# Moving the second feature batch's squares and residuals from the Vector engine to GpSimd, with new hand-over semaphores

A Trainium2 kernel in raw Bass, reviewed for correctness before it was run.

## The reference

~~~python
import numpy as np
import jax
import jax.numpy as jnp
def _softmax(x, axis=-1):
    return jax.nn.softmax(x, axis=axis)
def _gelu(x):
    return jax.nn.gelu(x, approximate=True)
def _silu(x):
    return jax.nn.silu(x)
def _sigmoid(x):
    return jax.nn.sigmoid(x)
def _layernorm(x, axis=-1, eps=1e-05):
    m = jnp.mean(x, axis=axis, keepdims=True)
    v = jnp.var(x, axis=axis, keepdims=True)
    return (x - m) / jnp.sqrt(v + eps)
def _scatter_add(tgt, idx, src, axis=0):
    return tgt.at[idx].add(src)
def _segment_sum(src, seg, n):
    return jax.ops.segment_sum(src, seg, n)
kernel_name = 'mk_dlrm_tower_d1_rec_r8_78c79f'
def setup_inputs(seed: int=0):
    np.random.seed(seed)
    _w = jnp.asarray
    def _rec_inputs():
        import jax
        import jax.numpy as jnp
        _tk = jax.random.key(seed)
        dense_ctx = jax.random.normal(jax.random.fold_in(_tk, 190), (2048, 16), jnp.float32)
        ids = jnp.stack([jax.random.randint(jax.random.fold_in(_tk, 200 + f), (2048,), 0, v, jnp.int32) for f, v in enumerate([1250, 1250, 125000, 1250, 1250, 1250, 1000, 12500, 1000, 1000, 1250, 125000, 125000, 12500, 12500, 12500, 12500, 1000, 1000, 1250, 1000, 1250, 1250, 12500, 1000, 12500, 1000, 12500, 1000, 1000, 1000, 1000])], axis=1)
        tbl_0 = 0.05 * jax.random.normal(jax.random.fold_in(_tk, 500 + 0), (1250, 64), jnp.float32)
        tbl_1 = 0.05 * jax.random.normal(jax.random.fold_in(_tk, 500 + 1), (1250, 64), jnp.float32)
        tbl_2 = 0.05 * jax.random.normal(jax.random.fold_in(_tk, 500 + 2), (125000, 64), jnp.float32)
        tbl_3 = 0.05 * jax.random.normal(jax.random.fold_in(_tk, 500 + 3), (1250, 64), jnp.float32)
        tbl_4 = 0.05 * jax.random.normal(jax.random.fold_in(_tk, 500 + 4), (1250, 64), jnp.float32)
        tbl_5 = 0.05 * jax.random.normal(jax.random.fold_in(_tk, 500 + 5), (1250, 64), jnp.float32)
        tbl_6 = 0.05 * jax.random.normal(jax.random.fold_in(_tk, 500 + 6), (1000, 64), jnp.float32)
        tbl_7 = 0.05 * jax.random.normal(jax.random.fold_in(_tk, 500 + 7), (12500, 64), jnp.float32)
        tbl_8 = 0.05 * jax.random.normal(jax.random.fold_in(_tk, 500 + 8), (1000, 64), jnp.float32)
        tbl_9 = 0.05 * jax.random.normal(jax.random.fold_in(_tk, 500 + 9), (1000, 64), jnp.float32)
        tbl_10 = 0.05 * jax.random.normal(jax.random.fold_in(_tk, 500 + 10), (1250, 64), jnp.float32)
        tbl_11 = 0.05 * jax.random.normal(jax.random.fold_in(_tk, 500 + 11), (125000, 64), jnp.float32)
        tbl_12 = 0.05 * jax.random.normal(jax.random.fold_in(_tk, 500 + 12), (125000, 64), jnp.float32)
        tbl_13 = 0.05 * jax.random.normal(jax.random.fold_in(_tk, 500 + 13), (12500, 64), jnp.float32)
        tbl_14 = 0.05 * jax.random.normal(jax.random.fold_in(_tk, 500 + 14), (12500, 64), jnp.float32)
        tbl_15 = 0.05 * jax.random.normal(jax.random.fold_in(_tk, 500 + 15), (12500, 64), jnp.float32)
        tbl_16 = 0.05 * jax.random.normal(jax.random.fold_in(_tk, 500 + 16), (12500, 64), jnp.float32)
        tbl_17 = 0.05 * jax.random.normal(jax.random.fold_in(_tk, 500 + 17), (1000, 64), jnp.float32)
        tbl_18 = 0.05 * jax.random.normal(jax.random.fold_in(_tk, 500 + 18), (1000, 64), jnp.float32)
        tbl_19 = 0.05 * jax.random.normal(jax.random.fold_in(_tk, 500 + 19), (1250, 64), jnp.float32)
        tbl_20 = 0.05 * jax.random.normal(jax.random.fold_in(_tk, 500 + 20), (1000, 64), jnp.float32)
        tbl_21 = 0.05 * jax.random.normal(jax.random.fold_in(_tk, 500 + 21), (1250, 64), jnp.float32)
        tbl_22 = 0.05 * jax.random.normal(jax.random.fold_in(_tk, 500 + 22), (1250, 64), jnp.float32)
        tbl_23 = 0.05 * jax.random.normal(jax.random.fold_in(_tk, 500 + 23), (12500, 64), jnp.float32)
        tbl_24 = 0.05 * jax.random.normal(jax.random.fold_in(_tk, 500 + 24), (1000, 64), jnp.float32)
        tbl_25 = 0.05 * jax.random.normal(jax.random.fold_in(_tk, 500 + 25), (12500, 64), jnp.float32)
        tbl_26 = 0.05 * jax.random.normal(jax.random.fold_in(_tk, 500 + 26), (1000, 64), jnp.float32)
        tbl_27 = 0.05 * jax.random.normal(jax.random.fold_in(_tk, 500 + 27), (12500, 64), jnp.float32)
        tbl_28 = 0.05 * jax.random.normal(jax.random.fold_in(_tk, 500 + 28), (1000, 64), jnp.float32)
        tbl_29 = 0.05 * jax.random.normal(jax.random.fold_in(_tk, 500 + 29), (1000, 64), jnp.float32)
        tbl_30 = 0.05 * jax.random.normal(jax.random.fold_in(_tk, 500 + 30), (1000, 64), jnp.float32)
        tbl_31 = 0.05 * jax.random.normal(jax.random.fold_in(_tk, 500 + 31), (1000, 64), jnp.float32)
        _rk = jax.random.fold_in(_tk, 7)
        W_top1 = 0.0441942 * jax.random.normal(jax.random.fold_in(_tk, 801), (512, 512), jnp.float32)
        W_top2 = 0.0441942 * jax.random.normal(jax.random.fold_in(_tk, 802), (512, 256), jnp.float32)
        W_top3 = 0.0625 * jax.random.normal(jax.random.fold_in(_tk, 803), (256, 1), jnp.float32)
        b_top1 = jnp.zeros((512,), jnp.float32)
        b_top2 = jnp.zeros((256,), jnp.float32)
        return (dense_ctx, ids, tbl_0, tbl_1, tbl_2, tbl_3, tbl_4, tbl_5, tbl_6, tbl_7, tbl_8, tbl_9, tbl_10, tbl_11, tbl_12, tbl_13, tbl_14, tbl_15, tbl_16, tbl_17, tbl_18, tbl_19, tbl_20, tbl_21, tbl_22, tbl_23, tbl_24, tbl_25, tbl_26, tbl_27, tbl_28, tbl_29, tbl_30, tbl_31, W_top1, b_top1, W_top2, b_top2, W_top3)
    dense_ctx, ids, tbl_0, tbl_1, tbl_2, tbl_3, tbl_4, tbl_5, tbl_6, tbl_7, tbl_8, tbl_9, tbl_10, tbl_11, tbl_12, tbl_13, tbl_14, tbl_15, tbl_16, tbl_17, tbl_18, tbl_19, tbl_20, tbl_21, tbl_22, tbl_23, tbl_24, tbl_25, tbl_26, tbl_27, tbl_28, tbl_29, tbl_30, tbl_31, W_top1, b_top1, W_top2, b_top2, W_top3 = _rec_inputs()
    def _L0_rec_setup():
        import jax, jax.numpy as jnp
        import numpy as np
        NUM_FIELDS = 32
        BATCH = 2048
        EMBED_DIM = 64
        _pairs = np.array([(i, j) for i in range(NUM_FIELDS - 1) for j in range(i + 1, NUM_FIELDS)], dtype=np.int32)
        ROW = jnp.asarray(_pairs[:, 0])
        COL = jnp.asarray(_pairs[:, 1])
        key = jax.random.key(seed)
        x = jax.random.normal(key, (BATCH, NUM_FIELDS, EMBED_DIM), dtype=jnp.float32)
        return {'x': x}
    _L0_rec_all = _L0_rec_setup()
    _L0_rec_in = {k: v for k, v in _L0_rec_all.items() if k in ()}
    del _L0_rec_all
    return {'dense_ctx': dense_ctx, 'ids': ids, 'tbl_0': tbl_0, 'tbl_1': tbl_1, 'tbl_2': tbl_2, 'tbl_3': tbl_3, 'tbl_4': tbl_4, 'tbl_5': tbl_5, 'tbl_6': tbl_6, 'tbl_7': tbl_7, 'tbl_8': tbl_8, 'tbl_9': tbl_9, 'tbl_10': tbl_10, 'tbl_11': tbl_11, 'tbl_12': tbl_12, 'tbl_13': tbl_13, 'tbl_14': tbl_14, 'tbl_15': tbl_15, 'tbl_16': tbl_16, 'tbl_17': tbl_17, 'tbl_18': tbl_18, 'tbl_19': tbl_19, 'tbl_20': tbl_20, 'tbl_21': tbl_21, 'tbl_22': tbl_22, 'tbl_23': tbl_23, 'tbl_24': tbl_24, 'tbl_25': tbl_25, 'tbl_26': tbl_26, 'tbl_27': tbl_27, 'tbl_28': tbl_28, 'tbl_29': tbl_29, 'tbl_30': tbl_30, 'tbl_31': tbl_31, 'W_top1': W_top1, 'b_top1': b_top1, 'W_top2': W_top2, 'b_top2': b_top2, 'W_top3': W_top3}
def reference(dense_ctx, ids, tbl_0, tbl_1, tbl_2, tbl_3, tbl_4, tbl_5, tbl_6, tbl_7, tbl_8, tbl_9, tbl_10, tbl_11, tbl_12, tbl_13, tbl_14, tbl_15, tbl_16, tbl_17, tbl_18, tbl_19, tbl_20, tbl_21, tbl_22, tbl_23, tbl_24, tbl_25, tbl_26, tbl_27, tbl_28, tbl_29, tbl_30, tbl_31, W_top1, b_top1, W_top2, b_top2, W_top3):
    import jax
    import jax.numpy as jnp
    def _L0_rec_ref(x):
        import jax, jax.numpy as jnp
        import numpy as np
        NUM_FIELDS = 32
        BATCH = 2048
        EMBED_DIM = 64
        _pairs = np.array([(i, j) for i in range(NUM_FIELDS - 1) for j in range(i + 1, NUM_FIELDS)], dtype=np.int32)
        ROW = jnp.asarray(_pairs[:, 0])
        COL = jnp.asarray(_pairs[:, 1])
        s = jnp.sum(x, axis=-1)
        return s[:, ROW] * s[:, COL]
    e = jnp.stack([tbl_0[ids[:, 0]], tbl_1[ids[:, 1]], tbl_2[ids[:, 2]], tbl_3[ids[:, 3]], tbl_4[ids[:, 4]], tbl_5[ids[:, 5]], tbl_6[ids[:, 6]], tbl_7[ids[:, 7]], tbl_8[ids[:, 8]], tbl_9[ids[:, 9]], tbl_10[ids[:, 10]], tbl_11[ids[:, 11]], tbl_12[ids[:, 12]], tbl_13[ids[:, 13]], tbl_14[ids[:, 14]], tbl_15[ids[:, 15]], tbl_16[ids[:, 16]], tbl_17[ids[:, 17]], tbl_18[ids[:, 18]], tbl_19[ids[:, 19]], tbl_20[ids[:, 20]], tbl_21[ids[:, 21]], tbl_22[ids[:, 22]], tbl_23[ids[:, 23]], tbl_24[ids[:, 24]], tbl_25[ids[:, 25]], tbl_26[ids[:, 26]], tbl_27[ids[:, 27]], tbl_28[ids[:, 28]], tbl_29[ids[:, 29]], tbl_30[ids[:, 30]], tbl_31[ids[:, 31]]], axis=1)
    z = _L0_rec_ref(e)
    z = z.reshape(z.shape[0], -1)
    h = jnp.concatenate([z, dense_ctx], axis=1)
    h = jnp.maximum(h @ W_top1 + b_top1, 0.0)
    h = jnp.maximum(h @ W_top2 + b_top2, 0.0)
    y = h @ W_top3
    return y
_drawn_inputs = setup_inputs
def setup_inputs(seed=0):
    import zlib
    import numpy as np
    out = dict(_drawn_inputs(seed))
    spreads = {'b_top1': (0.0, 0.1), 'b_top2': (0.0, 0.1)}
    factors = {}
    for name, (base, spread) in spreads.items():
        noise = np.random.default_rng([zlib.crc32(name.encode()), seed]).standard_normal(out[name].shape)
        drawn = base * np.exp(spread * noise) if base else spread * noise
        out[name] = jnp.asarray(drawn.astype(out[name].dtype))
    for name, factor in factors.items():
        out[name] = (out[name] * factor).astype(out[name].dtype)
    return out
~~~

## The kernel before

This version passed the check below.

Parts that the change does not touch are left out, as marked.

~~~python
from contextlib import ExitStack
import numpy as np
import concourse.bass as bass
from concourse import mybir
F32 = mybir.dt.float32
BF16 = mybir.dt.bfloat16
I32 = mybir.dt.int32
U32 = mybir.dt.uint32
ALU = mybir.AluOpType
ACT = mybir.ActivationFunctionType
AX = mybir.AxisListType
P = 128
BATCH = 2048
D = 64
TILES = BATCH // P
GROUPS = 4
GT = TILES // GROUPS
GB = GT * P
ROWS = [1250, 1250, 125000, 1250, 1250, 1250, 1000, 12500, 1000, 1000, 1250, 125000, 125000, 12500, 12500,
        12500, 12500, 1000, 1000, 1250, 1000, 1250, 1250, 12500, 1000, 12500, 1000, 12500, 1000, 1000, 1000, 1000]
FIELDS = len(ROWS)
NMID = 5
NFIRST = 2
HOT_RING = 10
ADDED = (0, 1)
NSLOT = 5
SLOTS_OF = ((0,), (1,), (2, 3), (4, 2), (3, 0))
SMALL = sorted((f for f in range(FIELDS) if ROWS[f] < 2000), key=lambda f: -ROWS[f])
MIDDLE = [f for f in range(FIELDS) if 2000 <= ROWS[f] < 20000]
LARGE = [f for f in range(FIELDS) if ROWS[f] >= 20000]
GATHERED = LARGE + MIDDLE[NMID:]
NSMALL, NBIG = len(SMALL), len(GATHERED)
NSTREAM = NSMALL + NMID
ORDER = SMALL + GATHERED[:NFIRST] + MIDDLE[:NMID] + GATHERED[NFIRST:]
# ... lines 35 to 38 left out
HALF = P // 2
QA, QB = 20, 16
PACKS_A = -(-sum(ROWS[f] > HALF * QB for f in SMALL) // 2)
PACKS_B = -(-(NSMALL - 2 * PACKS_A) // 2)
PACKS = PACKS_A + PACKS_B
NA, NB = 2 * PACKS_A, NSMALL - 2 * PACKS_A
SROWS = PACKS_A * QA + PACKS_B * QB
CA_COLS = NA * QA
SCOLS = CA_COLS + NB * QB
SCOLS_PAD = 2 * SROWS
CHUNKS = 4
CROWS = SROWS // CHUNKS
QM = -(-12500 // P)
DH = D // 2
SLOT = QM * DH
# ... lines 54 to 56 left out
Q = [QA] * NA + [QB] * NB + [QM] * NMID
FROWS = 3 * NSTREAM + 2
FPAD = 96
ONE = 3 * NSTREAM
assert FROWS <= FPAD
FEAT_BATCHES = [(0, GT), (GT, TILES - GT)]
FEAT_BANKS = [(0, 0, GT), (1, 0, GT), (0, GT, 6), (0, GT + 6, 6), (1, GT, 6), (1, GT + 6, 6)]
FEAT_NEEDS = [1, 2, 3, 3, 4, 4]
FEAT_BESIDE = {9: (2, 3), 12: (4, 5)}
DENSE = 16
H1, H2 = 512, 256
K1 = FIELDS * (FIELDS - 1) // 2 + DENSE
EARLY = K1 // 2
KE = EARLY // P
MT1, MT2 = H1 // P, H2 // P
MAGIC = 1.5 * 2.0 ** 23
# ... lines 73 to 87 left out
L_MID, L_DIAG, L_ROWS = 13, 128, 138
# ... lines 89 to 95 left out
NI = PACKS + GT
SMALL_HOTS = GROUPS * NI
SMALL_PICKS = TILES
AHEAD = 36
PICK_RING = 4
FIRST_PICK = 10
MID_PICKS = GROUPS * NMID
SUMMED_AFTER = (3, 4, 2, 6, 8)
SPLIT_AFTER = (2, 3, 1, 4, 5)
PIECES = sum(len(x) for x in SLOTS_OF)
def hots_beside(g, m):
    n = HOT_RING
    u = g * MT1 + m
    return [j for j in range(n) if 1 + j * (MT1 * GROUPS - 4) // n == u]
def first_picks(g, m):
    j = g * MT1 + m - FIRST_PICK
    return [j] if 0 <= j < NMID else []
def late_hot(g, m):
    j = HOT_RING + g * NMID + m
    return [j] if g < GROUPS - 2 else []
def h1_columns(m):
    return [slice(0, GB)] if m < MT1 - 1 else [slice(0, GB // 2), slice(GB // 2, GB)]
TAKES_BESIDE = ((0, 1), (2,), (3,), (4,))
def h1_pieces(g, m, half):
    return (MT1 + 1) * g + m + 1 + (half if m == MT1 - 1 else 0)
def l1_done(u):
    return MT1 * (u + 1) if u < GROUPS else MT1 * GROUPS + (MT1 + MT2) * (u - GROUPS) + MT1
def dlrm_tower(nc, dense, ids, qconst, hotc, maskc, small, mids, big, w1, b1, w2, b2, w3, out):
    ctx = ExitStack()
    with ctx:
        def sb(name, shape, dt):
            return ctx.enter_context(nc.sbuf_tensor(name, shape, dt))
        def ps(name, shape, dt=F32):
            return ctx.enter_context(nc.psum_tensor(name, shape, dt))
        def sem(name):
            return ctx.enter_context(nc.semaphore(name))
        slots = sb("slots", [P, NSLOT, SLOT], F32)
        lot = sb("lot", [P, CHUNKS * SLOT], F32)
        small_sb = lot[:, :].rearrange("p (r d) -> p r d", d=D)
        h1part = lot[:, 0:MT1 * BATCH].rearrange("p (u m b) -> p u m b", u=GROUPS, m=MT1)
        h1T = lot[:, MT1 * BATCH:MT1 * BATCH + 2 * MT1 * GB].rearrange("p (u m b) -> p u m b", u=2, m=MT1)
        n_ft = TILES * FPAD // 2
        featA, featB = (slots[:, NSLOT - 1, i * n_ft:(i + 1) * n_ft].bitcast(BF16).rearrange(
            "p (t f) -> p t f", t=TILES) for i in (0, 1))
        n_id = TILES * NSTREAM
        tmp = [slots[:, NSLOT - 1, 2 * n_ft + i * n_id:2 * n_ft + (i + 1) * n_id].rearrange(
            "p (t f) -> p t f", t=TILES) for i in range(3)]
        assert 2 * n_ft + 3 * n_id <= SLOT
        tail = slots[:, :, :].rearrange("p s c -> p (s c)")[:, 0:6 * H2]
        h2 = tail[:, 0:4 * H2].rearrange("p (r t j) -> p r t j", r=2, t=2)
        b2_sb, w3_sb = tail[:, 4 * H2:5 * H2], tail[:, 5 * H2:6 * H2]
        ids_sb = sb("ids_sb", [P, TILES, FIELDS], I32)
        q_sb = sb("q_sb", [P, 2 * NSTREAM + QM], F32)
        lom = sb("lom", [P, TILES, NMID], F32)
        iota = q_sb[:, 2 * NSTREAM:2 * NSTREAM + QM]
        featAT = sb("featAT", [FPAD, BATCH], BF16)
        w2_sb = sb("w2_sb", [P, H1 // P, H2], F32)
        feat_rows = sb("feat_rows", [P, BATCH // 2], F32)
        featBT = feat_rows[0:FPAD, :].bitcast(BF16)
        hotc_sb = sb("hotc_sb", [FPAD, (PACKS + NMID) * P], BF16)
        maskc_sb = sb("maskc_sb", [FPAD, SCOLS], BF16)
        ident = sb("ident", [P, P], F32)
        identb = sb("identb", [P, P], BF16)
        sums = sb("sums", [P, SROWS], F32)
        both = sb("both", [P, 2 * SCOLS_PAD], F32)
        wide, wrest = both[:, 0:SCOLS_PAD], both[:, SCOLS_PAD:2 * SCOLS_PAD]
        wlast = sb("wlast", [P, SCOLS_PAD], BF16)
        msums = sb("msums", [P, NMID, QM], F32)
        mrest = both[:, 0:NMID * QM].rearrange("p (k q) -> p k q", k=NMID)
        assert NMID * QM <= 2 * SCOLS_PAD
        mlast = sb("mlast", [P, NMID, QM], BF16)
        def upper(x):
            return x.bitcast(BF16).rearrange("p (c h) -> p c h", h=2)[:, :, 1]
        parts = [upper(wide[:, :]), upper(wrest[:, :]), wlast[:, :]]
        mparts = [[upper(msums[:, r, :]), upper(mrest[:, r, :]), mlast[:, r, :]] for r in range(NMID)]
        n_hot = PACKS * GB // 2
        area = sb("area", [P, 2 * n_hot], F32)
        hot_at = (0, n_hot, CHUNKS * SLOT - 2 * n_hot, CHUNKS * SLOT - n_hot)
        assert hot_at[2] >= (GROUPS - 1) * MT1 * GB
        hots = [(area, area, lot, lot)[g][:, hot_at[g]:hot_at[g] + n_hot].bitcast(BF16).rearrange(
            "p (k b) -> p k b", k=PACKS) for g in range(GROUPS)]
        zE = area[:, 0:TILES * EARLY].rearrange("p (t k) -> p t k", t=TILES)
        zL = area[:, TILES * EARLY:TILES * EARLY + GT * EARLY].rearrange("p (t k) -> p t k", t=GT)
        rows = sb("rows", [P, NFIRST, TILES, D], F32)
        hotm = sb("hotm", [P, HOT_RING, GB], BF16)
        mask_z = sb("mask_z", [P, 2 * KE * GB], F32)
        masks = mask_z[:, 0:GT * SCOLS].bitcast(BF16).rearrange("p (r t c) -> p r t c", r=2, t=GT)
# ... lines 183 to 186 left out
        assert n_last <= min(BATCH // 2, GT * SCOLS)
        n_h2 = 6 * H2
        rows_last = [x.rearrange("p (f t d) -> p f t d", f=NBIG - NFIRST, t=GT) for x in [rows_a, rows_b] + [
            slots[:, :, :].rearrange("p s c -> p (s c)")[:, n_h2 + g * n_last:n_h2 + (g + 1) * n_last]
            for g in range(GROUPS - 2)]]
        assert n_h2 + (GROUPS - 2) * n_last <= NSLOT * SLOT
        unread = sb("unread", [P, 2, GT, QM], BF16)
        s = sb("s", [P, TILES, FIELDS], F32)
        dense_sb = sb("dense_sb", [P, TILES, DENSE], F32)
        zT = mask_z[:, :].rearrange("p (u c b) -> p u c b", u=2, c=KE)
        w1_sb = sb("w1_sb", [P, K1 // P, H1], F32)
        b1_sb = sb("b1_sb", [P, MT1], F32)
        y_sb = sb("y_sb", [P, TILES], F32)
        psD = ps("psD", [P, 3, 512])
        psL = ps("psL", [P, 2, 512])
        psZ = ps("psZ", [P, 1, 512])
        psH = ps("psH", [P, 2, 512])
        def pick_bank(n):
            return (psL[:, 0, :], psL[:, 1, :], psH[:, 0, :], psH[:, 1, :])[n % PICK_RING]
        def out_bank(g, m, t):
            if (g, m, t) == (GROUPS - 1, MT2 - 1, 1):
                return psZ[:, 0, 0:H2]
            return psH[:, (l1_done(GROUPS + g) + m) % 2, t * H2:(t + 1) * H2]
        d_ids = sem("d_ids")
        d_q = sem("d_q")
        d_const = sem("d_const")
        d_dense = sem("d_dense")
        d_small = [sem(f"d_small{c}") for c in range(CHUNKS)]
        d_mid = [[sem(f"d_mid{k}_{i}") for i in range(len(SLOTS_OF[k]))] for k in range(NMID)]
        d_added = {k: sem(f"d_added{k}") for k in ADDED}
        d_w1 = sem("d_w1")
        d_w2 = sem("d_w2")
        d_vec = sem("d_vec")
        d_big = [[sem(f"d_big{f}_{g}") for g in range(GROUPS)] for f in range(NBIG)]
        d_out = sem("d_out")
        ident_zero = sem("ident_zero")
        ident_ready = sem("ident_ready")
        chain = sem("chain")
        feat_ready = sem("feat_ready")
        featT_done = sem("featT_done")
        featT_copied = sem("featT_copied")
        dist_done = sem("dist_done")
        hot_done = sem("hot_done")
        small_summed = sem("small_summed")
        mid_summed = sem("mid_summed")
        parts_ready = sem("parts_ready")
        mparts_ready = sem("mparts_ready")
        picked = sem("picked")
        taken = sem("taken")
        zE_ready = sem("zE_ready")
        zL_body = sem("zL_body")
        zL_ready = sem("zL_ready")
        zT_done = sem("zT_done")
        zT_copied = sem("zT_copied")
        h_done = sem("h_done")
        part_copied = sem("part_copied")
        h1_added = sem("h1_added")
        h1_ready = sem("h1_ready")
        h2_ready = sem("h2_ready")
        y_made = sem("y_made")
        d_last = sem("d_last")
        block = ctx.enter_context(nc.Block())
        @block.sync
        def _(sp):
            sp.dma_start(ids_sb[:, :, :], ids).then_inc(d_ids, 16)
            sp.dma_start(q_sb[:, :], qconst).then_inc(d_q, 16)
            for c in range(CHUNKS):
                sp.dma_start(lot[:, c * SLOT:(c + 1) * SLOT],
                             small[:, c * SLOT:(c + 1) * SLOT]).then_inc(d_small[c], 16)
            for k in ADDED:
                sp.dma_start(slots[:, SLOTS_OF[k][0], :], mids[k][:, 0, :]).then_inc(d_mid[k][0], 16)
            sp.dma_start(dense_sb[:, :, :], dense).then_inc(d_dense, 16)
            sp.dma_start(b1_sb[:, :], b1).then_inc(d_vec, 16)
            def mid_half(k, i):
                sp.dma_start(slots[:, SLOTS_OF[k][i], :], mids[k][:, i, :]).then_inc(d_mid[k][i], 16)
            places = [(k, i) for k in range(NMID) for i in range(len(SLOTS_OF[k]))]
            for n, (k, i) in enumerate(places):
                if n == NSLOT - 1:
                    sp.wait_ge(featT_done, len(FEAT_BANKS))
                if n >= NSLOT:
                    sp.wait_ge(mid_summed, n - NSLOT + 1)
                if k not in ADDED:
                    mid_half(k, i)
                if n == 3:
                    sp.dma_start(w1_sb[:, :, :], w1).then_inc(d_w1, 16)
                    sp.dma_start(w2_sb[:, :, :], w2).then_inc(d_w2, 16)
            sp.wait_ge(mid_summed, PIECES)
            sp.dma_start(b2_sb, b2).then_inc(d_last, 16)
            sp.dma_start(w3_sb, w3).then_inc(d_last, 16)
            sp.wait_ge(y_made, TILES)
            sp.dma_start(out, y_sb[:, :]).then_inc(d_out, 16)
            sp.wait_ge(d_out, 16)
        @block.gpsimd
        def _(pool):
            pool.memset(ident[:, :], 0.0).then_inc(ident_zero, 1)
            pool.memset(identb[:, :], 0.0).then_inc(ident_zero, 1)
            pool.wait_ge(ident_zero, 2)
            for m in (identb, ident):
                pool.affine_select(out=m[:, :], in_=m[:, :], compare_op=ALU.not_equal, fill=1.0, base=0,
                                   pattern=[[-1, P]], channel_multiplier=1).then_inc(ident_ready, 1)
            pool.wait_ge(d_ids, 16)
            def gather(f, t):
                pool.indirect_dma_start(
                    out=rows[:, f, t, :] if f < NFIRST else rows_last[t // GT][:, f - NFIRST, t % GT, :], out_offset=None, in_=big[f],
                    in_offset=bass.IndirectOffsetOnAxis(
                        ap=ids_sb[:, t, NSTREAM + f:NSTREAM + f + 1].bitcast(U32), axis=0),
                ).then_inc(d_big[f][t // GT], 16)
            def add_half_rows(k):
                pool.wait_ge(d_mid[k][0], 16)
                pool.dma_start(slots[:, SLOTS_OF[k][0], :], mids[k][:, 1, :], accum_op=ALU.add,
                               max_dma_last_dim=2 * SLOT).then_inc(d_added[k], 16)
            def four(f, g):
                for t in range(g * GT, (g + 1) * GT):
                    gather(f, t)
            four(0, 0)
            pool.wait_ge(featT_done, len(FEAT_BANKS))
            four(1, 0)
            pool.wait_ge(dist_done, 24)
            four(0, 1)
            pool.wait_ge(dist_done, 33)
            four(1, 1)
            for k in ADDED:
                add_half_rows(k)
            for n, (g, f) in enumerate(((2, 0), (2, 1), (3, 0), (3, 1))):
                pool.wait_ge(picked, 3 + GT * n)
                four(f, g)
            pool.wait_ge(picked, SMALL_PICKS)
            step = 0
            for g in range(GROUPS):
                if g == 1:
                    pool.wait_ge(zE_ready, 2)
                if g == 2:
                    pool.wait_ge(mid_summed, PIECES)
                    step = l1_done(GROUPS - 1) + 1
                for f in range(NFIRST, NBIG):
                    if step:
                        pool.wait_ge(h_done, step if g >= 2 else min(step, l1_done(GROUPS - 1)))
                    four(f, g)
                    step += 2 if g == 0 else 1 + (f - NFIRST) % 2
        @block.scalar
        def _(act):
            n = 0
            act.dma_start(hotc_sb[:, :], hotc).then_inc(d_const, 16)
            act.dma_start(maskc_sb[:, :], maskc).then_inc(d_const, 16)
            def copy_feat(i):
                which, t0, nt = FEAT_BANKS[i]
                act.wait_ge(featT_done, i + 1)
                act.activation((featAT, featBT)[which][:, t0 * P:(t0 + nt) * P],
                               psH[0:FPAD, i % 2, :].bitcast(BF16)[:, 0:nt * P], ACT.Copy).then_inc(featT_copied, 1)
            def indicator(dst, cols, tiles=None):
                nonlocal n
                act.wait_ge(dist_done, n + 1)
                src = psD[:, n % 3, 0:cols]
                if tiles:
# ... lines 341 to 343 left out
            def small_hot(g, i):
# ... lines 345 to 348 left out
                if i < PACKS:
                    indicator(hots[g][:, i, :], GB)
                else:
                    indicator(masks[:, g % 2, i - PACKS, :], SCOLS)
            def mid_hot(j):
# ... lines 354 to 381 left out
                copy_zT(0, c)
            for g in range(GROUPS):
                early_part(g)
            for c in range(KE):
                copy_zT(GROUPS, c)
            for g in range(GROUPS):
                for m in range(MT1):
                    for i, b in enumerate(h1_columns(m)):
                        act.wait_ge(h1_added, h1_pieces(g, m, i))
                        act.activation(h1T[:, g % 2, m, b], h1T[:, g % 2, m, b], ACT.Relu).then_inc(h1_ready, 1)
                    for j in late_hot(g, m):
                        mid_hot(j)
                for j in late_hot(g, MT1):
                    mid_hot(j)
                if g + 1 < GROUPS:
                    for c in range(KE):
                        copy_zT(GROUPS + g + 1, c)
        @block.vector
        def _(dve):
            v = nc.vector
            done = [0]
            def link(ins):
                done[0] += 1
                ins.then_inc(chain, 1)
                dve.wait_ge(chain, done[0])
            for ft in (featA, featB):
                v.memset(ft[:, :, ONE:FPAD], 1.0)
            link(v.memset(wide[:, :], 0.0))
            dve.wait_ge(d_ids, 16)
            dve.wait_ge(d_q, 16)
            def features(ft, t0, nt):
                x, x1, x2 = (ft[:, t0:t0 + nt, i * NSTREAM:(i + 1) * NSTREAM] for i in range(3))
                sq = tmp[2][:, t0:t0 + nt, :]
                link(v.tensor_tensor(sq, x, x, ALU.mult))
                link(v.tensor_copy(x1, sq))
                v.tensor_tensor(x2, sq, x1, ALU.subtract).then_inc(feat_ready, 1)
            for b, (t0, nt) in enumerate(FEAT_BATCHES):
                tt = slice(t0, t0 + nt)
                q_b = q_sb[:, 0:NSTREAM].unsqueeze(1).to_broadcast([P, nt, NSTREAM])
                rq_b = q_sb[:, NSTREAM:2 * NSTREAM].unsqueeze(1).to_broadcast([P, nt, NSTREAM])
                raw, hi = ids_sb[:, tt, 0:NSTREAM], featA[:, tt, 0:NSTREAM]
                link(v.scalar_tensor_tensor(out=tmp[0][:, tt, :], in0=raw, scalar=0.5, in1=rq_b, op0=ALU.add,
                                            op1=ALU.mult))
                link(v.tensor_scalar(tmp[1][:, tt, :], tmp[0][:, tt, :], -0.5, MAGIC, ALU.add, ALU.add))
                link(v.tensor_scalar_add(hi, tmp[1][:, tt, :], -MAGIC))
                features(featA, t0, nt)
                link(v.tensor_tensor(tmp[0][:, tt, :], hi, q_b, ALU.mult))
                link(v.tensor_tensor(featB[:, tt, 0:NSTREAM], raw, tmp[0][:, tt, :], ALU.subtract))
                v.tensor_tensor(lom[:, tt, :], raw[:, :, NSMALL:NSTREAM], tmp[0][:, tt, NSMALL:NSTREAM], ALU.subtract)
                features(featB, t0, nt)
            def halves(x, half, width):
                pp = slice(half * HALF, (half + 1) * HALF)
                na = width * QA * PACKS_A
                return [x[pp, c0:c1].rearrange("p (k h q) -> p k h q", h=width, q=q)[:, :, half % width, :]
                        for c0, c1, q in ((0, na, QA), (na, width * SROWS, QB))]
            def split_small():
                for half in (0, 1):
                    for ab in (0, 1):
                        last = v.tensor_copy(halves(wide, half, 2)[ab], halves(sums, half, 1)[ab])
                link(last)
                link(v.tensor_tensor(wrest[:, :], wide[:, :], parts[0], ALU.subtract))
                v.tensor_tensor(wlast[:, :], wrest[:, :], parts[1], ALU.subtract).then_inc(parts_ready, 1)
            def small_take(g):
                dve.wait_ge(hot_done, NI * (g + 1))
                for t in range(GT):
                    n = g * GT + t
                    dve.wait_ge(picked, n + 1)
                    v.tensor_tensor(prod[:, t, :], pick_bank(n)[:, 0:SCOLS], masks[:, g % 2, t, :],
                                    ALU.mult).then_inc(taken, 1)
                dve.wait_ge(taken, GT * (g + 1))
                tt = slice(g * GT, (g + 1) * GT)
                v.reduce_sum(s[:, tt, 0:NA], prod[:, :, 0:CA_COLS].rearrange("p t (f q) -> p t f q", q=QA),
                             axis=AX.X)
                link(v.reduce_sum(s[:, tt, NA:NSMALL],
                                  prod[:, :, CA_COLS:SCOLS].rearrange("p t (f q) -> p t f q", q=QB), axis=AX.X))
            def mid_sum(k, i):
                r = slots[:, SLOTS_OF[k][i], :]
                if k in ADDED:
                    dve.wait_ge(d_added[k], 16)
                    v.reduce_sum(msums[:, k, :], r.rearrange("p (r d) -> p r d", d=DH), axis=AX.X).then_inc(mid_summed, 1)
                else:
                    dve.wait_ge(d_mid[k][i], 16)
                    v.reduce_sum(msums[:, k, i * QM // 2:(i + 1) * QM // 2], r.rearrange("p (r d) -> p r d", d=D),
                                 axis=AX.X).then_inc(mid_summed, 1)
            def mid_parts(k):
                dve.wait_ge(mid_summed, SUMMED_AFTER[k])
                link(v.tensor_tensor(mrest[:, k, :], msums[:, k, :], mparts[k][0], ALU.subtract))
                v.tensor_tensor(mlast[:, k, :], mrest[:, k, :], mparts[k][1], ALU.subtract).then_inc(mparts_ready, 1)
            def mid_take(j):
                g, k = divmod(j, NMID)
                n = SMALL_PICKS + j
                dve.wait_ge(picked, n + 1)
                dve.wait_ge(taken, n - 1)
                for t in range(GT):
                    tile = g * GT + t
                    last = v.scalar_tensor_tensor(out=unread[:, n % 2, t, :], in0=iota, scalar=lom[:, tile, k:k + 1],
                                                  in1=psL[:, n % 2, t * QM:(t + 1) * QM],
                                                  op0=ALU.is_equal, op1=ALU.mult,
                                                  accum_out=s[:, tile, MID0 + k:MID0 + k + 1])
                last.then_inc(taken, 1)
            def big_rows(f, g0, g1):
                for g in range(g0, g1):
                    dve.wait_ge(d_big[f][g], 16 * GT)
                tt = slice(g0 * GT, g1 * GT)
                link(v.reduce_sum(s[:, tt, BIG0 + f:BIG0 + f + 1], rows[:, f, tt, :], axis=AX.X))
            def outer(dst, tt, i0, ni, j0, nj):
                nt = tt.stop - tt.start
                return v.tensor_tensor(dst.rearrange("p t (i j) -> p t i j", j=nj),
                                       s[:, tt, i0:i0 + ni].unsqueeze(3).to_broadcast([P, nt, ni, nj]),
                                       s[:, tt, j0:j0 + nj].unsqueeze(2).to_broadcast([P, nt, ni, nj]), ALU.mult)
            def by_one(dst, tt, i0, ni, j):
                nt = tt.stop - tt.start
                return v.tensor_tensor(dst, s[:, tt, i0:i0 + ni],
                                       s[:, tt, j:j + 1].to_broadcast([P, nt, ni]), ALU.mult)
            def diagonal(dst, tt, i0, nb, b, d):
                x = s[:, tt, i0:i0 + nb * b].rearrange("p t (k i) -> p t k i", i=b)
                return v.tensor_tensor(dst.rearrange("p t (k i) -> p t k i", i=b - d),
                                       x[:, :, :, 0:b - d], x[:, :, :, d:b], ALU.mult)
            def early_small(tt):
                v.tensor_copy(zE[:, tt, 0:DENSE], dense_sb[:, tt, :])
# ... lines 502 to 517 left out
            def late_body(g):
                tt = slice(g * GT, (g + 1) * GT)
                by_one(zL[:, :, 0:L_MID], tt, 9, 13, 22)
                v.tensor_tensor(zL[:, :, L_MID:L_DIAG].rearrange("p t (j i) -> p t j i", i=MID0),
                                s[:, tt, MID0:MID0 + 5].unsqueeze(3).to_broadcast([P, GT, 5, MID0]),
                                s[:, tt, 0:MID0].unsqueeze(2).to_broadcast([P, GT, 5, MID0]),
                                ALU.mult).then_inc(zL_body, 1)
            def late_last(g):
                tt = slice(g * GT, (g + 1) * GT)
                for f in range(NFIRST, NBIG):
                    dve.wait_ge(d_big[f][g], 16 * GT)
                link(v.reduce_sum(s[:, tt, LAST0:FIELDS].rearrange("p t f -> p f t"), rows_last[g],
                                  axis=AX.X))
                c = L_DIAG
# ... lines 532 to 534 left out
                for j in range(28, FIELDS):
                    last = by_one(zL[:, :, c:c + j], tt, 0, j, j)
                    c += j
                last.then_inc(zL_ready, 1)
            def late_z(g):
                if g:
                    dve.wait_ge(zT_done, KE * (GROUPS + g))
                dve.wait_ge(taken, SMALL_PICKS + NMID * (g + 1))
                late_body(g)
                late_last(g)
            def add_half(g, m):
                if g >= 2 and m == 0:
                    dve.wait_ge(h_done, l1_done(GROUPS + g - 2) + MT2)
                n = l1_done(GROUPS + g) - MT1 + m
                dve.wait_ge(h_done, n + 1)
                if g == 0 and m == 0:
                    dve.wait_ge(part_copied, MT1 * GROUPS)
                for b in h1_columns(m):
                    v.tensor_tensor(h1T[:, g % 2, m, b], psH[:, n % 2, b], h1part[:, g, m, b],
                                    ALU.add).then_inc(h1_added, 1)
            second = slice(TILES // 2, TILES)
            def outputs(g, m):
                n = l1_done(GROUPS + g) + m
                dve.wait_ge(h_done, n + 1)
                if g == 0 and m == 0:
                    dve.wait_ge(d_last, 32)
                u = MT2 * g + m
                if u >= 2:
                    dve.wait_ge(y_made, 2 * (u - 1))
                if g == GROUPS - 1 and m == MT2 - 1:
                    for t in (0, 1):
                        dve.wait_ge(h_done, n + 1 + t)
                        v.tensor_tensor(h2[:, m, t, :], out_bank(g, m, t), b2_sb,
                                        ALU.add).then_inc(h2_ready, 1)
                        dve.wait_ge(h2_ready, u + 1 + t)
                        tile = g * GT + 2 * m + t
                        v.scalar_tensor_tensor(out=h2[:, m, t, :], in0=h2[:, m, t, :], scalar=0.0, in1=w3_sb,
                                               op0=ALU.max, op1=ALU.mult,
                                               accum_out=y_sb[:, tile:tile + 1]).then_inc(y_made, 1)
                    return
                v.tensor_tensor(h2[:, m, :, :], psH[:, n % 2, :].rearrange("p (t j) -> p t j", t=2),
                                b2_sb.unsqueeze(1).to_broadcast([P, 2, H2]), ALU.add).then_inc(h2_ready, 1)
                dve.wait_ge(h2_ready, u + 1)
                for t in (0, 1):
                    tile = g * GT + 2 * m + t
                    v.scalar_tensor_tensor(out=h2[:, m, t, :], in0=h2[:, m, t, :], scalar=0.0, in1=w3_sb,
                                           op0=ALU.max, op1=ALU.mult,
                                           accum_out=y_sb[:, tile:tile + 1]).then_inc(y_made, 1)
            for c in range(CHUNKS):
                dve.wait_ge(d_small[c], 16)
                rr = slice(c * CROWS, (c + 1) * CROWS)
                v.reduce_sum(sums[:, rr], small_sb[:, rr, :], axis=AX.X).then_inc(small_summed, 1)
            dve.wait_ge(small_summed, CHUNKS)
            split_small()
            small_take(0)
# ... lines 590 to 592 left out
            small_take(2)
            dve.wait_ge(d_dense, 16)
            early_small(slice(0, GT))
            early_group(0)
# ... lines 597 to 630 left out
        def _(pe):
            t_ = nc.tensor
            pe.wait_ge(ident_ready, 2)
            def feat_bank(i):
                which, t0, nt = FEAT_BANKS[i]
                pe.wait_ge(feat_ready, FEAT_NEEDS[i])
                if i >= 2:
                    pe.wait_ge(featT_copied, i - 1)
                o = psH[0:FPAD, i % 2, :].bitcast(BF16)
                for t in range(nt):
                    last = t_.transpose(o[:, t * P:(t + 1) * P], (featA, featB)[which][:, t0 + t, :], identb[:, :])
                last.then_inc(featT_done, 1)
            nd = 0
            def dist_bank():
# ... lines 645 to 649 left out
            def small_dist(g, i):
                o = dist_bank()
                if i < PACKS:
                    t_.matmul(o, hotc_sb[:, i * P:(i + 1) * P], featAT[:, g * GB:(g + 1) * GB],
                              start=True, stop=True).then_inc(dist_done, 1)
                else:
                    c = (g * GT + i - PACKS) * P
                    t_.matmul(o[:, 0:SCOLS], featBT[:, c:c + P], maskc_sb[:, 0:SCOLS],
# ... lines 658 to 662 left out
            def small_pick(g, t):
# ... lines 664 to 668 left out
                for k in range(PACKS):
                    c0, c1 = pack_span(k)
                    for i in range(3):
                        last = t_.matmul(pick_bank(n)[:, c0:c1], hots[g][:, k, t * P:(t + 1) * P],
                                         parts[i][:, c0:c1], start=(i == 0), stop=(i == 2))
                last.then_inc(picked, 1)
            def mid_pick(j):
                g, k = divmod(j, NMID)
# ... lines 677 to 681 left out
                for t in range(GT):
                    for i in range(3):
                        last = t_.matmul(psL[:, n % 2, t * QM:(t + 1) * QM], hotm[:, j % HOT_RING, t * P:(t + 1) * P],
                                         mparts[k][i], start=(i == 0), stop=(i == 2))
                last.then_inc(picked, 1)
            def transposes(u, c):
                z = zE[:, u * GT:(u + 1) * GT, :] if u < GROUPS else zL
                if u < GROUPS and c == 0:
                    pe.wait_ge(zE_ready, u + 1)
                if u >= GROUPS:
                    pe.wait_ge(zL_body if c == 0 else zL_ready, u - GROUPS + 1)
                n = u * KE + c
                if n >= 1:
                    pe.wait_ge(zT_copied, n)
                for t in range(GT):
                    last = t_.transpose(psZ[:, 0, t * P:(t + 1) * P], z[:, t, c * P:(c + 1) * P], ident[:, :])
                last.then_inc(zT_done, 1)
            def h_bank_free(n):
                r = n - 2
# ... lines 701 to 707 left out
                if i < MT1:
                    pe.wait_ge(h1_added, h1_pieces(g, i, 1))
                else:
                    pe.wait_ge(h2_ready, g * MT2 + i - MT1 + 1)
            def layer1(u, m):
                n = l1_done(u) - MT1 + m
                h_bank_free(n)
                k0 = 0 if u < GROUPS else KE
                for c in range(KE):
                    pe.wait_ge(zT_copied, u * KE + c + 1)
                    last = t_.matmul(psH[:, n % 2, :], w1_sb[:, k0 + c, m * P:(m + 1) * P], zT[:, u % 2, c, :],
                                     start=(c == 0), stop=(c == KE - 1))
                last.then_inc(h_done, 1)
            def layer2(g, m, t0, t1):
                n = l1_done(GROUPS + g) + m
                if t0 == 0:
                    h_bank_free(n)
                for t in range(t0, t1):
                    for c in range(MT1):
                        pe.wait_ge(h1_ready, h1_pieces(g, c, m))
                        b = (2 * m + t) * P
                        last = t_.matmul(out_bank(g, m, t), h1T[:, g % 2, c, b:b + P],
                                         w2_sb[:, c, :], start=(c == 0), stop=(c == MT1 - 1))
                    if g == GROUPS - 1 and m == MT2 - 1:
                        last.then_inc(h_done, 1)
                if t1 == 2 and not (g == GROUPS - 1 and m == MT2 - 1):
                    last.then_inc(h_done, 1)
            feat_bank(0)
            feat_bank(1)
# ... lines 737 to 783 left out
def lookup_constants(bf16):
    q = np.array(Q, np.float32)
    qconst = np.concatenate([q, 1.0 / q, np.arange(QM, dtype=np.float32)]).astype(np.float32)
    qconst = np.ascontiguousarray(np.broadcast_to(qconst[None], (P, 2 * NSTREAM + QM)))
    def columns(field_of, k_of):
        n = len(k_of)
        c = np.zeros((FPAD, n), np.float32)
        for col in range(n):
# ... lines 792 to 795 left out
            c[f, col] = -2.0 * k
            c[NSTREAM + f, col] = 1.0
            c[2 * NSTREAM + f, col] = 1.0
            high = float(np.float32(k * k).astype(bf16))
            c[ONE, col] = high
# ... lines 801 to 803 left out
    for pack in range(PACKS):
        for half in (0, 1):
            f = 2 * pack + half
            f_hot += [f if f < NSMALL else None] * HALF
            k_hot += list(range(HALF))
    for m in range(NMID):
# ... lines 810 to 814 left out
def kernel(**inputs):
# ... lines 816 to 828 left out
    for pack in range(PACKS):
        q = QA if pack < PACKS_A else QB
        pair = [padded(SMALL[f], HALF, q) if f < NSMALL else np.zeros((HALF, q * D), np.float32)
                for f in (2 * pack, 2 * pack + 1)]
        small.append(np.concatenate(pair))
# ... lines 834 to 858 left out
    ap = {k: nc.dram_tensor(f"in_{k}", a.shape, _mybir.dt.from_np(a.dtype), kind="ExternalInput").ap()
          for k, a in arrays.items()}
    out = nc.dram_tensor("out_y", (P, TILES), _mybir.dt.float32, kind="ExternalOutput").ap()
# ... lines 862 to 867 left out
~~~

## The change

The Vector engine builds the digits `hi` and `lo` for all tiles, then their squares split into a bf16 head and remainder. For the second batch of twelve tiles, the three-step square, copy and subtract now runs on GpSimd between its first gathers and its later ones. The Vector engine hands over through `high_ready` and `low_ready` and can go on to the row sums sooner. `feat_ready` keeps its meaning of 1 to 4 finished feature blocks.

~~~diff
--- before.py
+++ after.py
@@ -140,8 +140,9 @@
         n_id = TILES * NSTREAM
         tmp = [slots[:, NSLOT - 1, 2 * n_ft + i * n_id:2 * n_ft + (i + 1) * n_id].rearrange(
             "p (t f) -> p t f", t=TILES) for i in range(3)]
         assert 2 * n_ft + 3 * n_id <= SLOT
+        squares = tmp[2]
         tail = slots[:, :, :].rearrange("p s c -> p (s c)")[:, 0:6 * H2]
         h2 = tail[:, 0:4 * H2].rearrange("p (r t j) -> p r t j", r=2, t=2)
         b2_sb, w3_sb = tail[:, 4 * H2:5 * H2], tail[:, 5 * H2:6 * H2]
         ids_sb = sb("ids_sb", [P, TILES, FIELDS], I32)
@@ -221,8 +222,11 @@
         d_out = sem("d_out")
         ident_zero = sem("ident_zero")
         ident_ready = sem("ident_ready")
         chain = sem("chain")
+        pool_chain = sem("pool_chain")
+        high_ready = sem("high_ready")
+        low_ready = sem("low_ready")
         feat_ready = sem("feat_ready")
         featT_done = sem("featT_done")
         featT_copied = sem("featT_copied")
         dist_done = sem("dist_done")
@@ -298,8 +302,22 @@
             def four(f, g):
                 for t in range(g * GT, (g + 1) * GT):
                     gather(f, t)
             four(0, 0)
+            t0, nt = FEAT_BATCHES[1]
+            steps = 0
+            for ft, digits in ((featA, high_ready), (featB, low_ready)):
+                x, x1, x2 = (ft[:, t0:t0 + nt, i * NSTREAM:(i + 1) * NSTREAM] for i in range(3))
+                sq = squares[:, t0:t0 + nt, :]
+                pool.wait_ge(digits, 1)
+                if steps:
+                    pool.wait_ge(feat_ready, 3)
+                nc.gpsimd.tensor_tensor(sq, x, x, ALU.mult).then_inc(pool_chain, 1)
+                pool.wait_ge(pool_chain, steps + 1)
+                nc.gpsimd.tensor_copy(x1, sq).then_inc(pool_chain, 1)
+                pool.wait_ge(pool_chain, steps + 2)
+                nc.gpsimd.tensor_tensor(x2, sq, x1, ALU.subtract).then_inc(feat_ready, 1)
+                steps += 2
             pool.wait_ge(featT_done, len(FEAT_BANKS))
             four(1, 0)
             pool.wait_ge(dist_done, 24)
             four(0, 1)
@@ -416,20 +434,31 @@
                 link(v.tensor_copy(x1, sq))
                 v.tensor_tensor(x2, sq, x1, ALU.subtract).then_inc(feat_ready, 1)
             for b, (t0, nt) in enumerate(FEAT_BATCHES):
                 tt = slice(t0, t0 + nt)
+                by_pool = b > 0
                 q_b = q_sb[:, 0:NSTREAM].unsqueeze(1).to_broadcast([P, nt, NSTREAM])
                 rq_b = q_sb[:, NSTREAM:2 * NSTREAM].unsqueeze(1).to_broadcast([P, nt, NSTREAM])
                 raw, hi = ids_sb[:, tt, 0:NSTREAM], featA[:, tt, 0:NSTREAM]
                 link(v.scalar_tensor_tensor(out=tmp[0][:, tt, :], in0=raw, scalar=0.5, in1=rq_b, op0=ALU.add,
                                             op1=ALU.mult))
                 link(v.tensor_scalar(tmp[1][:, tt, :], tmp[0][:, tt, :], -0.5, MAGIC, ALU.add, ALU.add))
-                link(v.tensor_scalar_add(hi, tmp[1][:, tt, :], -MAGIC))
-                features(featA, t0, nt)
+                last = v.tensor_scalar_add(hi, tmp[1][:, tt, :], -MAGIC)
+                if by_pool:
+                    last.then_inc(high_ready, 1)
+                    dve.wait_ge(high_ready, 1)
+                else:
+                    link(last)
+                    features(featA, t0, nt)
                 link(v.tensor_tensor(tmp[0][:, tt, :], hi, q_b, ALU.mult))
-                link(v.tensor_tensor(featB[:, tt, 0:NSTREAM], raw, tmp[0][:, tt, :], ALU.subtract))
+                last = v.tensor_tensor(featB[:, tt, 0:NSTREAM], raw, tmp[0][:, tt, :], ALU.subtract)
+                if by_pool:
+                    last.then_inc(low_ready, 1)
+                else:
+                    link(last)
                 v.tensor_tensor(lom[:, tt, :], raw[:, :, NSMALL:NSTREAM], tmp[0][:, tt, NSMALL:NSTREAM], ALU.subtract)
-                features(featB, t0, nt)
+                if not by_pool:
+                    features(featB, t0, nt)
             def halves(x, half, width):
                 pp = slice(half * HALF, (half + 1) * HALF)
                 na = width * QA * PACKS_A
                 return [x[pp, c0:c1].rearrange("p (k h q) -> p k h q", h=width, q=q)[:, :, half % width, :]
~~~

## The check

The check is the build for the chip, then a run in the instruction-level simulator with its race detector on. The run must end, and the outputs must be finite and agree with the reference within bounds. The ways it can end:

A. it passes
B. a data race: two accesses to the same memory (SBUF, PSUM or DRAM) that nothing orders, a PSUM bank conflict among them
C. a semaphore race: a wait that different increments can meet, or an increment or clear that is not ordered with a wait and can change what the wait sees
D. deadlock or hang: instructions wait on each other for ever, whether the build finds the cycle, the simulator stops, or the run times out
E. NaN or inf turns up in an output or on the way
F. wrong values: finite, but they differ from the reference by more than the check allows
G. a read of memory that was never written or still holds another tile's data, or an access out of bounds
H. the build refuses the kernel: no space, an operand or instruction that the hardware rules do not allow, or a check of the builder such as low-precision accumulation
I. the chip stops the program with an error

## The review, before the run

**Reuse of slot 4 (least trusted).** `featA`, `featB` and `tmp` are views of `slots[:, NSLOT - 1, ...]`. With `SLOT` = 98·32 = 3136 and `n_ft` = 768, `tmp[0]` occupies columns 1536 to 1951 of slot 4.

SP refills that slot at n = 4, where `places[4]` is (3, 0) and `SLOTS_OF[3][0]` is 4. The only guard is `sp.wait_ge(featT_done, len(FEAT_BANKS))`. Every earlier command on SP is a DMA with no wait on the Vector engine.

The chain behind the guard runs backwards as follows.
- `featT_done` = 6 needs `feat_bank(4)` and `feat_bank(5)`, which wait for `feat_ready` 4.
- Before the change, the Vector engine made that fourth increment in `features(featB, ...)`, after the `lom` instruction, so in-order completion covered `lom`.
- Now GpSimd makes it, after `pool.wait_ge(digits, 1)` on `low_ready`.
- `low_ready` is raised by the `featB` subtraction, which stands before `v.tensor_tensor(lom[:, tt, :], raw[...], tmp[0][:, tt, NSMALL:NSTREAM], ALU.subtract)`.

In batch 1, that `lom` instruction still reads `tmp[0]` for tiles 4 to 15, columns 21 to 25. Nothing the Vector engine signals after it reaches SP before the DMA into slot 4. The next Vector signals are `small_summed` and `parts_ready`.

The visible PE and ACT steps up to `feat_bank(5)` do not need those signals. `FEAT_BESIDE` places banks 2 to 5 at distances 9 and 12, inside group 0 (`NI` = 15). The first pick comes about 36 distances in. The omitted lines could hold another wait, but group 0's indicators write `area` and `masks` for the first time, so no Vector wait is expected there.

In time the read almost certainly finishes long before the DMA. The two accesses are still an unordered read and write of the same bytes, which the race detector should report.

**Other reads and writes in slot 4.** The `tmp[0]` product is linked before the `featB` subtraction. The last read of `tmp[1]` is the instruction that raises `high_ready`. GpSimd's last access is the one that makes `feat_ready` 4. All of these stay covered.

**`feat_ready` with two producers.** The Vector engine contributes 1 and 2. GpSimd contributes 3 and 4. GpSimd starts only after `high_ready`, which a later Vector instruction raises. Completion on that engine is in order, as `link(last)` in `split_small` already relies on. Thresholds 1 to 4 are unambiguous, and GpSimd's own wait for 3 can be met only by two Vector increments plus its first.

**GpSimd's internal chain.** `pool_chain` reaches 1, 2, 3 and 4, and each wait matches (`steps` is 0, then 2). These waits are needed: each step reads what the step before it wrote. Reuse of `sq` for `featB` is held by `pool.wait_ge(feat_ready, 3)`.

**Vector and GpSimd side by side.** The Vector engine uses `tmp[2]` tiles 0 to 3; GpSimd uses tiles 4 to 15. While the Vector engine reads `hi` (columns 0 to 25 of `featA`), GpSimd also reads `hi` and writes columns 26 to 77. These are disjoint. `dve.wait_ge(high_ready, 1)` replaces the link for the Vector engine's own read of `hi`.

**PE reads.** Digits, squares and the ones columns for batch 1 reach PE transitively through `high_ready` or `low_ready` and `feat_ready`. No uninitialised column appears.

**Deadlock.** GpSimd waits on Vector digits that depend only on `d_ids`, `d_q` and the Vector chain. There is no cycle. `done[0]` counts only real links, so `chain` still matches.

**Numerics and legality.** The three operations, dtypes and order are unchanged, so the same values are expected. All GpSimd operands are in SBUF. Three extra semaphores fit easily.

Chances: A 16%, B 74%, C 3%, D 1%, E 0.5%, F 2%, G 1%, H 2%, I 0.5%.
Forecast: B.

## The result

The version failed with a data race.

~~~text
RaceCondition: Single-core race (core 0)
WRITE(slots) without proper synchronization with prior op READ(slots) which is DVE instruction #21, but this WRITE is only synchronized with DVE instructions through #20. The current op is SDMA packets on HWDGE queue of SP (qSPDynamicHW) engines 0,1,2,3,4,5,6,7,8,9,10,11,12,13,14,15 (#14 on engine 0).
Prior Instruction I-767 : DVE TensorTensor out=[dt.float32@lom_set+20:[[80, 128], [1, 60]]] in=[dt.int32@ids_sb_set+149:[[512, 128], [32, 12], [1, 5]], dt.float32@slots_set+14205:[[15680, 128], [26, 12], [1, 5]]] op=AluOpType.subtract 
Current Instruction I-67 :  SP DMACopy wait:S[featT_done]>=6 out=[dt.float32@slots_set+12544:[[15680, 128], [1, 3136]]] in=[dt.float32@in_mid3_set:[[6272, 128], [1, 3136]]] queue=qSPDynamicHW mode=Copy oob_is_err=True cce_op=AluOpType.bypass single_packet=False ant_dge_precooked=True  update:S[d_mid3_0]+=16
~~~

## The repair

A later version passed the same check. Against the failing version:

~~~diff
--- before.py
+++ after.py
@@ -444,24 +444,24 @@
                 link(v.tensor_scalar(tmp[1][:, tt, :], tmp[0][:, tt, :], -0.5, MAGIC, ALU.add, ALU.add))
                 last = v.tensor_scalar_add(hi, tmp[1][:, tt, :], -MAGIC)
                 if by_pool:
                     last.then_inc(high_ready, 1)
                     dve.wait_ge(high_ready, 1)
                 else:
                     link(last)
                     features(featA, t0, nt)
                 link(v.tensor_tensor(tmp[0][:, tt, :], hi, q_b, ALU.mult))
+                v.tensor_tensor(lom[:, tt, :], raw[:, :, NSMALL:NSTREAM], tmp[0][:, tt, NSMALL:NSTREAM], ALU.subtract)
                 last = v.tensor_tensor(featB[:, tt, 0:NSTREAM], raw, tmp[0][:, tt, :], ALU.subtract)
                 if by_pool:
                     last.then_inc(low_ready, 1)
                 else:
                     link(last)
-                v.tensor_tensor(lom[:, tt, :], raw[:, :, NSMALL:NSTREAM], tmp[0][:, tt, NSMALL:NSTREAM], ALU.subtract)
                 if not by_pool:
                     features(featB, t0, nt)
             def halves(x, half, width):
                 pp = slice(half * HALF, (half + 1) * HALF)
                 na = width * QA * PACKS_A
                 return [x[pp, c0:c1].rearrange("p (k h q) -> p k h q", h=width, q=q)[:, :, half % width, :]
                         for c0, c1, q in ((0, na, QA), (na, width * SROWS, QB))]
             def split_small():
                 for half in (0, 1):
~~~

## Which parts matter

Each of these was run through the same check:

- only the part of the repair at lines 453 to 453 (from `last = v.tensor_tensor(featB[:, tt, 0:NSTREAM], raw, tmp[0][:, tt, :],`) of the failing version: failed with a data race ("RaceCondition: Single-core race (core 0) / WRITE(lom) without proper synchronization with prior op WRITE(lom) which is DVE instruction #21, but this WRITE is only synchronized with DVE instructions through #20. / Prior Instruction I-767 : DVE TensorTensor wait:S[chain]>=13 out=[dt.float32@lom_set+20:[[80, 128], [1, 60]]] in=[dt.int32@ids_sb_set+149:[[512, 128], [32, 12], [1, 5]], dt.float32@slots_set+14205:[[15680, 128], [26, 12], [1, 5]]] op=AluOpType.subtract ")
- only the part of the repair at lines 458 to 458 (from `v.tensor_tensor(lom[:, tt, :], raw[:, :, NSMALL:NSTREAM], tmp[0][:, tt`) of the failing version: read memory that it had not written, or went out of bounds ("RuntimeError: Attempt to read data for sbuf tensor lom (id: 10) accessed memory that's uninitialized")

## Why

**The fault.** The change moved the `feat_ready` increments for the second batch from the Vector engine to GpSimd. It left one Vector read outside the new hand-over. In trip `b = 1` of the batch loop the Vector engine issues, in this order:

- `last = v.tensor_tensor(featB[:, tt, 0:NSTREAM], raw, tmp[0][:, tt, :], ALU.subtract)`, then `last.then_inc(low_ready, 1)`;
- `v.tensor_tensor(lom[:, tt, :], raw[:, :, NSMALL:NSTREAM], tmp[0][:, tt, NSMALL:NSTREAM], ALU.subtract)`, with no increment.

The second instruction reads `tmp[0]`, which lies in slot 4 of `slots`. SP refills slot 4 at `places[4]` = (3, 0), after only `sp.wait_ge(featT_done, len(FEAT_BANKS))`.

Going back from that wait, `featT_done` 6 needs `feat_ready` 4. GpSimd now makes that increment, after waiting for `low_ready`. `low_ready` is raised before the `lom` subtraction, so the order known to SP ends one instruction short. Before the change the fourth increment came from `features(featB, ...)` on the Vector engine, after `lom`, and so covered it.

**The message, number by number.** Three memsets are Vector instructions 1 to 3. Trip `b = 0` issues twelve, 4 to 15. Trip `b = 1` issues three for the high digit (16 to 18), the product (19), the `featB` subtraction (20) and `lom` (21). The tool says the write is synchronized "through #20" and the open read is "#21".

The read address agrees. Slot 4 begins at 4 · 3136 = 12544 and `tmp[0]` begins 1536 further on. Tile 4 adds 4 · 26 = 104 and column 21 adds 21, which gives 14205. The write is all 3136 elements from 12544, read from `in_mid3`, with `S[featT_done]>=6` as its only printed wait. The message also settles that no omitted line on this path adds a later Vector wait.

**The repair.** It is one move: the `lom` line goes from after the `featB` subtraction to before it. Besides `raw`, `lom` needs only the product in `tmp[0]`, which is already linked, so the move is legal. `low_ready` is now raised by an instruction that follows `lom`. The path through GpSimd, PE and SP therefore covers the last Vector read of `tmp[0]`. This is a real ordering and does not merely hide the report.

**The two halves.** Neither works alone, as the runs show.

- Inserting the early `lom` and keeping the late one makes two writes of `lom`. In trip `b = 1` the `featB` subtraction between them is no longer linked, so the second write is ordered only behind the product. With the duplicate, the product becomes #20 and carries the thirteenth link, and the early `lom` is #21. That matches `wait:S[chain]>=13` and "through #20". This run stopped at its own race, so it does not show whether the `slots` race remained; the late `lom` would still read after `low_ready`.
- Deleting the late `lom` alone leaves `lom` unwritten, and the simulator reports an uninitialized read.

In trip `b = 0` the move is not needed, because `features(featB, t0, nt)` still follows `lom` on the Vector engine there. Moving the line only for `by_pool`, or raising `low_ready` from `lom` in place, should also serve (not run).

## On a chip

Nothing shown ran on a chip. The ordering is missing there too, and the Trainium skill's "Trainium Architecture — The Big Picture" calls unsynchronized access to the same memory a real hazard: if the DMA came first, `lom` for tiles 4 to 15 would be computed from table data and the middle-field picks would be wrong. By the code that is unlikely in time, since `lom` follows the `featB` subtraction with no wait, while three GpSimd steps, the remaining transposes and a DMA stand before the overwrite.

## The review in hindsight

The review forecast B and named the very pair of accesses that the tool reported. The deciding step was "`low_ready` is raised by the `featB` subtraction, which stands before" the `lom` line. It had first followed SP's single wait back to the engine that now makes the fourth `feat_ready` increment, and asked what that increment still covers. Its tiles 4 to 15 and columns 21 to 25 agree with the offset 14205 in the message.

It left 16% for a pass and noted that an omitted line could hold another wait; the message shows that none orders the DMA after instruction #21. Its judgement that the read would almost certainly finish first in time did not lead it away from the missing order. The accesses that it cleared in slot 4 did not appear in any report, and the repaired version, which leaves them as they were, passed.

## What to carry to other kernels

When work and its completion increment move to another engine, list every instruction that the old increment covered by standing before it in program order. Each one that a later access relies on needs its order restored: for example, it can now stand before the new hand-over increment, on an engine that completes in order, or get an increment of its own that the later access waits for. Scratch that shares memory with a later DMA target deserves this check first, since its last reader may be a side result such as `lom` that the moved work never uses. A line that has to move must be removed from its old place as well: here, either half of the move failed by itself.
